# A change to a kernel

A Trainium2 kernel in raw Bass for eight cores. Each change is traced through the code before it is run; then its result is given, and at the end why.

## The inputs

From the reference program:

~~~python
kernel_name = 'mk_early_fusion_d2_tok_img768_r4_0912c6'
~~~

The reference program's inputs, by name, type and shape, before any split over the cores:

~~~text
x: float32 [32, 3, 64, 64]
txt: float32 [32, 77, 192]
L0_tok_W: float32 [192, 768]
L0_tok_b: float32 [192]
L0_attn_qkv_weight: float32 [576, 192]
L0_attn_qkv_bias: float32 [576]
L0_attn_proj_weight: float32 [192, 192]
L0_attn_proj_bias: float32 [192]
L0_ffn_gate_w: float32 [8, 192]
L0_ffn_shared_gate: float32 [2, 768, 192]
L0_ffn_shared_up: float32 [2, 768, 192]
L0_ffn_shared_down: float32 [2, 192, 768]
L0_ffn_routed_gate: float32 [8, 768, 192]
L0_ffn_routed_up: float32 [8, 768, 192]
L0_ffn_routed_down: float32 [8, 192, 768]
L1_attn_W_in: float32 [192, 1548]
L1_attn_conv_w: float32 [4, 1548]
L1_attn_theta_raw: float32 [1, 1, 12, 64, 1]
L1_attn_w_int_raw: float32 [1, 1, 6, 2, 64, 1]
L1_attn_decay_slopes: float32 [12]
L1_attn_score_scale: float32 [12]
L1_attn_score_bias: float32 [12]
L1_attn_phase_scale: float32 [12]
L1_attn_gated_norm_weight: float32 [1536]
L1_attn_W_readout: float32 [12, 128, 384]
L1_attn_W_gate: float32 [192, 1536]
L1_attn_W_out: float32 [2304, 192]
L1_ffn_ln1_g: float32 [192]
L1_ffn_ln1_b: float32 [192]
L1_ffn_qkv_w: float32 [576, 192]
L1_ffn_proj_w: float32 [192, 192]
L1_ffn_proj_b: float32 [192]
L1_ffn_ln2_g: float32 [192]
L1_ffn_ln2_b: float32 [192]
L1_ffn_gate_w: float32 [8, 192]
L1_ffn_gate_b: float32 [8]
L1_ffn_w1: float32 [8, 768, 192]
L1_ffn_b1: float32 [8, 768]
L1_ffn_w2: float32 [8, 192, 768]
L1_ffn_b2: float32 [8, 192]
~~~

## The kernel

This version passes the check below. Parts that the changes do not touch are left out, as marked.

~~~python
from contextlib import ExitStack, contextmanager
import numpy as np
import concourse.bass as bass
from concourse import mybir
F32 = mybir.dt.float32
BF16 = mybir.dt.bfloat16
I32 = mybir.dt.int32
ALU = mybir.AluOpType
ACT = mybir.ActivationFunctionType
X = mybir.AxisListType.X
NCORES = 8
BALL, NP_, NTXT, D = 32, 16, 77, 192
B = BALL // NCORES
L = NP_ + NTXT
T = B * L
TP = 124
TPG = 3
SPG = 4
GT = TP * TPG
G = T // GT
NTILE = T // TP
# ... lines 22 to 24 left out
HID, NE = 768, 8
IC = HID // 128
assert GT == SPG * L and G * GT == T and G == 1
class Core:
    def __init__(self, nc, ctx):
# ... lines 30 to 32 left out
        self.H = self.sb(ctx, "H", [TP, NTILE * D])
# ... lines 34 to 42 left out
        self.PS = ctx.enter_context(nc.psum_tensor("PS", [128, 8, 512], F32))
    def sb(self, ctx, name, shape, dt=F32):
        return ctx.enter_context(self.nc.sbuf_tensor(name, shape, dt))
# ... lines 46 to 58 left out
TTP = BALL * NTXT // NTT
# ... lines 60 to 67 left out
def embed(k, a, loads, mw):
    nc = k.nc
    KC = KP // 128
    with k.phase() as ctx:
# ... lines 72 to 97 left out
        with nc.Block() as block:
            @block.sync
            def _(sp):
# ... lines 101 to 108 left out
                for q in range(B):
                    for row, p, t, n in rows_of(q * L + NP_, NTXT):
                        sp.dma_start(k.H[p:p + n, t * D:(t + 1) * D], a["txt"][q, row:row + n, :]).then_inc(joined, 16)
                sp.wait_ge(ev, 1)
                for q in range(B):
                    for row, p, t, n in rows_of(q * L, NP_):
                        sp.dma_start(k.H[p:p + n, t * D:(t + 1) * D], tok[q * NP_ + row:q * NP_ + row + n, NTT, :]).then_inc(joined, 16)
# ... lines 116 to 123 left out
            def _(v):
# ... lines 125 to 131 left out
                for g, (tiles, p) in enumerate(groups):
                    cols = slice(tiles[0], tiles[-1] + 1)
# ... lines 134 to 147 left out
                    for x in tiles:
                        v.tensor_scalar(tok[0:p, x, :], tok[0:p, x, :], mv[0:p, x, 0:1], rs[0:p, x:x + 1],
                                        ALU.subtract, ALU.mult).then_inc(normed, 1)
# ... lines 151 to 157 left out
            def _(pe):
# ... lines 159 to 165 left out
                for q, (_, p) in enumerate(groups):
                    pe.wait_ge(am_ready, q + 1)
                    pe.transpose(k.PS[:, 4, q * TTP:q * TTP + p], am[0:p, q, 0:128], k.ident[0:p, 0:p])
                    ins = pe.transpose(k.PS[0:D1, 5, q * TTP:q * TTP + p], am[0:p, q, 128:D], k.ident[0:p, 0:p])
                ins.then_inc(turned, 1)
            @block.scalar
            def _(act):
                setup_scalar(act)
                def root(g):
                    tiles, p = groups[g]
                    cols = slice(tiles[0], tiles[-1] + 1)
# ... lines 177 to 181 left out
                for m in range(NPT):
                    act.wait_ge(mm, m + 1)
                    act.activation(tok[:, NTT + m, :], k.PS[:, m, 0:D], ACT.Copy).then_inc(ev, 1)
# ... lines 185 to 187 left out
def layernorm(k, tag, src, keep=None, gain=None, loads=None, add=None):
    nc = k.nc
    with k.phase() as ctx:
        st = k.sb(ctx, tag + "st", [TP, NTILE * 6])
        mv = k.sb(ctx, tag + "mv", [TP, NTILE * 2])
        sd = k.sb(ctx, tag + "sd", [TP, NTILE])
        rs = k.sb(ctx, tag + "rs", [TP, NTILE])
        xt = k.sb(ctx, tag + "xt", [TP, NTILE, D])
# ... lines 196 to 204 left out
        with nc.Block() as block:
# ... lines 206 to 213 left out
            if add:
                @block.gpsimd
                def _(po):
                    po.tensor_tensor(add[0][:, :], add[0][:, :], add[1][:, :], ALU.add)
            @block.vector
            def _(v):
                for t in range(NTILE):
                    v.bn_stats(st[:, t * 6:(t + 1) * 6], src[:, t * D:(t + 1) * D]).then_inc(stats, 1)
                v.wait_ge(stats, NTILE)
                for t in range(NTILE):
# ... lines 224 to 227 left out
                for t in range(NTILE):
                    dst = xt[:, t, :] if keep is None else keep[:, t * D:(t + 1) * D]
                    v.tensor_scalar(dst, src[:, t * D:(t + 1) * D], mv[:, t * 2:t * 2 + 1],
                                    rs[:, t:t + 1], ALU.subtract, ALU.mult).then_inc(xt_ready, 1)
            @block.tensor
            def _(pe):
                if keep is not None:
                    return
                for j in range(NTILE):
                    pe.wait_ge(xt_ready, j + 1)
                    pe.transpose(k.PS[:, 0, j * TP:(j + 1) * TP], xt[:, j, 0:128], k.ident[0:TP, 0:TP])
                    ins = pe.transpose(k.PS[0:D1, 1, j * TP:(j + 1) * TP], xt[:, j, 128:D], k.ident[0:TP, 0:TP])
                ins.then_inc(turned, 1)
            @block.scalar
            def _(act):
                act.wait_ge(aggr, NTILE)
# ... lines 244 to 250 left out
                for c, (dst, n) in enumerate(((k.x0, 128), (k.x1, D1))):
                    dst = dst[0:n, :]
                    if gain:
                        act.activation(dst, k.PS[0:n, c, 0:GT], ACT.Identity,
                                       scale=gb[0:n, 2 * c:2 * c + 1], bias=gb[0:n, 2 * c + 1:2 * c + 2])
                    else:
                        act.activation(dst, k.PS[0:n, c, 0:GT], ACT.Copy)
class AttentionWeights:
    def __init__(self, k, ctx, tag, w, proj):
        cols = w.shape[1]
        self.w0 = k.sb(ctx, tag + "w0", [128, cols])
        self.w1 = k.sb(ctx, tag + "w1", [128, cols])
        self.p0 = k.sb(ctx, tag + "p0", [128, D])
        self.p1 = k.sb(ctx, tag + "p1", [128, D])
        self.loads = [(self.w0[:, :], w[0:128, :]), (self.w1[:, :], w[128:256, :]), (self.p0[:, :], proj[0:128, :]),
                      (self.p1[:, :], proj[128:256, :])]
        self.w_in = nc_sem(k, tag + "w_in")
# ... lines 268 to 274 stand in the diff
    WQK = 2 * NC * 128
    WC = WQK + D
    VA = HD + 1
    RING = 4
    with k.phase() as ctx:
        w0, w1, p0, p1 = aw.w0, aw.w1, aw.p0, aw.p1
        kbd, vo = k.kbd, k.vo
        qT = k.sb(ctx, tag + "qT", [128, NC, GT])
        P = k.sb(ctx, tag + "P", [L, RING, 4, L])
        PT = k.sb(ctx, tag + "PT", [L, RING, 4, L])
        mx = k.sb(ctx, tag + "mx", [L, RING, 4])
        rz = k.sb(ctx, tag + "rz", [L, 2, HEADS])
        o = k.sb(ctx, tag + "o", [L, 2, HEADS, HD])
        oT0 = k.sb(ctx, tag + "oT0", [128, GT])
        oT1 = k.sb(ctx, tag + "oT1", [128, GT])
        sm = k.sb(ctx, tag + "sm", [128, 16])
        names = ("smooth_max", "smooth_ln", "smooth_sum", "smooth_exp", "smooth_cs", "smooth_inv", "smoothed",
# ... lines 292 to 295 left out
        SB, KB, TB, TO, OB = (0, 1, 2), (3, 4, 5), (4, 5), 3, (6, 7)
        def after(e, sem, count):
            if count > 0:
                e.wait_ge(s[sem], count)
        def ready(e):
            e.wait_ge(aw.w_in, 16 * len(aw.loads))
            if smooth:
                e.wait_ge(s["smoothed"], 4)
        def scores_of(n):
            return k.PS[0:L, SB[n % len(SB)], 0:4 * L].rearrange("p (j l) -> p j l", j=4)
        def values_of(u):
            return k.PS[0:L, OB[u // 2], (u % 2) * D:(u % 2 + 1) * D]
        def result_of(u):
            return k.PS[0:L, OB[u % 2], 0:HEADS * VA]
        with nc.Block() as block:
            @block.sync
            def _(sp):
                if sync_work:
                    sync_work(sp)
            @block.gpsimd
            def _(po):
                po.memset(oT1[D1:128, :], 0.0).then_inc(s["rows_set"], 1)
                po.wait_ge(s["rows_set"], 1)
# ... lines 319 to 324 stand in the diff
                if smooth:
                    v.wait_ge(aw.w_in, 16 * len(aw.loads))
                    for c, (ww, n) in enumerate(((w0, 128), (w1, D1))):
                        v.tensor_reduce(sm[0:n, 2 + c:3 + c], ww[0:n, :], X, ALU.max, apply_absolute_value=True).then_inc(s["smooth_max"], 1)
                    v.wait_ge(s["smooth_ln"], 4)
                    for c, n in enumerate((128, D1)):
                        v.tensor_scalar(sm[0:n, 6 + c:7 + c], sm[0:n, 6 + c:7 + c], -0.65, None, ALU.mult).then_inc(s["smooth_sum"], 1)
                    v.wait_ge(s["smooth_sum"], 2)
                    for c, n in enumerate((128, D1)):
                        v.scalar_tensor_tensor(sm[0:n, 8 + c:9 + c], sm[0:n, 4 + c:5 + c], 0.35, sm[0:n, 6 + c:7 + c],
                                               ALU.mult, ALU.add).then_inc(s["smooth_sum"], 1)
                    v.wait_ge(s["smooth_exp"], 2)
                    for c, n in enumerate((128, D1)):
                        v.tensor_scalar(sm[0:n, 10 + c:11 + c], sm[0:n, 10 + c:11 + c], 4.0 / 3.0, None, ALU.mult).then_inc(s["smooth_cs"], 1)
                    v.wait_ge(s["smooth_cs"], 2)
# ... lines 340 to 346 left out
                    for c, (xx, ww, n) in enumerate(((k.x0, w0, 128), (k.x1, w1, D1))):
                        v.tensor_scalar(ww[0:n, :], ww[0:n, :], sm[0:n, 12 + c:13 + c], None, ALU.mult).then_inc(s["smoothed"], 1)
                        v.tensor_scalar(xx[0:n, :], xx[0:n, :], sm[0:n, 14 + c:15 + c], None, ALU.mult).then_inc(s["smoothed"], 1)
                ready(v)
                def keep_k(c):
                    v.wait_ge(s["k_mm"], c + 1)
                    for j in (2, 3):
                        r = slice(32 * j, 32 * j + 32)
                        src = k.PS[r, KB[c], 0:GT].rearrange("p (s l) -> p s l", s=SPG)
                        ins = v.tensor_copy(kbd[r, c, :, j, :], src)
                    ins.then_inc(s["k_ev_v"], 1)
                def shift(n):
# ... lines 359 to 363 left out
                    v.tensor_tensor(P[:, h, :, :], scores_of(n), mx[:, h, :].unsqueeze(2).to_broadcast([L, 4, L]),
                                    ALU.subtract).then_inc(s["s_free"], 1)
                def keep_v(u):
                    v.wait_ge(s["v_mm"], 2 * (u // 2 + 1))
                    v.tensor_copy(vo[:, u, :, 0:HD], values_of(u).rearrange("p (h d) -> p h d", d=HD)).then_inc(s["v_ev"], 1)
                def normalise(u):
                    h = u % 2
                    v.wait_ge(s["o_mm"], NC * (u + 1))
                    oo = result_of(u).rearrange("p (h d) -> p h d", d=VA)
                    v.reciprocal(rz[:, h, :], oo[:, :, HD]).then_inc(s["rz_ready"], 1)
                    v.wait_ge(s["rz_ready"], u + 1)
                    after(v, "o_turned", u - 1)
                    v.tensor_tensor(o[:, h, :, :], oo[:, :, 0:HD], rz[:, h, :].unsqueeze(2).to_broadcast([L, HEADS, HD]),
                                    ALU.mult).then_inc(s["o_ready"], 1)
                for c in range(NC):
                    keep_k(c)
                for u in range(SPG):
                    keep_v(u)
                for n in range(NU):
# ... lines 383 to 390 stand in the diff
                    r = resid[:, j * D:(j + 1) * D]
                    v.tensor_tensor(r, k.PS[0:TP, SB[j], 0:D], r, ALU.add)
            @block.scalar
            def _(act):
                if smooth:
                    act.wait_ge(s["smooth_max"], 2)
                    for c, n in enumerate((128, D1)):
                        for q, src in ((0, k.gmax), (2, sm[:, 2:4])):
                            act.activation(sm[0:n, 4 + q + c:5 + q + c], src[0:n, c:c + 1], ACT.Ln).then_inc(s["smooth_ln"], 1)
                    act.wait_ge(s["smooth_sum"], 4)
                    for c, n in enumerate((128, D1)):
                        act.activation(sm[0:n, 10 + c:11 + c], sm[0:n, 8 + c:9 + c], ACT.Exp).then_inc(s["smooth_exp"], 1)
                ready(act)
                act.preload_act_table(ACT.Exp)
                def keep_q(c):
                    act.wait_ge(s["q_mm"], c + 1)
                    act.activation(qT[:, c, :], k.PS[:, SB[c], 0:GT], ACT.Copy).then_inc(s["q_ev"], 1)
                def keep_k(c):
                    act.wait_ge(s["k_mm"], c + 1)
                    for j in (0, 1):
                        r = slice(32 * j, 32 * j + 32)
                        src = k.PS[r, KB[c], 0:GT].rearrange("p (s l) -> p s l", s=SPG)
                        ins = act.activation(kbd[r, c, :, j, :], src, ACT.Copy)
                    ins.then_inc(s["k_ev_a"], 1)
# ... lines 415 to 418 left out
                def turned_p(n):
                    act.wait_ge(s["p_turned"], n + 1)
                    after(act, "o_mm", n - RING + 1)
                    act.activation(PT[:, n % RING, :, :], k.PS[0:L, TB[n % 2], 0:4 * L].rearrange("p (j l) -> p j l", j=4),
                                   ACT.Copy).then_inc(s["pt_ready"], 1)
                def turned_out(u):
                    act.wait_ge(s["o_turned"], u + 1)
                    act.activation(oT0[:, u * L:(u + 1) * L], k.PS[:, TO, 0:L], ACT.Copy)
                    act.activation(oT1[0:D1, u * L:(u + 1) * L], k.PS[0:D1, TO, L:2 * L], ACT.Copy).then_inc(s["ot_ready"], 1)
# ... lines 428 to 440 left out
            def _(pe):
                ready(pe)
                def q_or_k(half, c):
                    wc = slice((half * NC + c) * 128, (half * NC + c + 1) * 128)
                    y = k.PS[:, (SB, KB)[half][c], 0:GT]
                    pe.matmul(y, w0[:, wc], k.x0[:, :], start=True, stop=False)
                    pe.matmul(y, w1[:, wc], k.x1[:, :], start=False, stop=True).then_inc(s[("q_mm", "k_mm")[half]], 1)
                def values(u):
                    t = slice(u * L, (u + 1) * L)
# ... lines 450 to 460 left out
                def turn(n):
# ... lines 462 to 466 left out
                    for j in range(4):
                        ins = pe.transpose(k.PS[0:L, TB[n % 2], j * L:(j + 1) * L], P[:, n % RING, j, :], k.ident[0:L, 0:L])
                    ins.then_inc(s["p_turned"], 1)
                def weigh(n):
# ... lines 471 to 474 left out
                    for j in range(4):
                        hd = 4 * c + j
                        ins = pe.matmul(result_of(u)[:, hd * VA:(hd + 1) * VA], PT[:, n % RING, j, :], vo[:, u, hd, :],
                                        start=True, stop=True)
                    ins.then_inc(s["o_mm"], 1)
# ... lines 480 to 500 left out
                def project(j):
                    pe.wait_ge(s["ot_ready"], ((j + 1) * TP - 1) // L + 1)
                    t = slice(j * TP, (j + 1) * TP)
# ... lines 504 to 514 left out
SLOTS = 3
class ExpertBuffers:
    def __init__(self, k, ctx, tag, up, down, n_up, gate, gate_b=None):
# ... lines 518 to 521 left out
        self.f0 = k.sb(ctx, tag + "f0", [128, SLOTS, n_up])
        self.f1 = k.sb(ctx, tag + "f1", [128, SLOTS, n_up])
        self.fd = k.sb(ctx, tag + "fd", [128, SLOTS, IC * D])
        self.ul, self.rl = (k.sb(ctx, tag + n, [128, SLOTS, n_up], BF16) for n in ("ul", "rl"))
        self.dl = k.sb(ctx, tag + "dl", [128, SLOTS, IC * D], BF16)
        self.w_in = [nc_sem(k, tag + f"w_in{h}") for h in range(SLOTS)]
        self.up_low = nc_sem(k, tag + "up_low")
        self.down_low = nc_sem(k, tag + "down_low")
# ... lines 530 to 532 left out
        self.gbias = k.sb(ctx, tag + "gbias", [TP, NE])
        self.gate_in = nc_sem(k, tag + "gate_in")
        self.n_gate = 2 + (gate_b is not None)
    def load_gate(self, sp):
        sp.dma_start(self.g0[:, :], self.gate[0:128, :]).then_inc(self.gate_in, 16)
        sp.dma_start(self.g1[:, :], self.gate[128:D, :]).then_inc(self.gate_in, 16)
        if self.gate_b is not None:
            sp.dma_start(self.gbias[:, :], self.gate_b.to_broadcast([TP, NE])).then_inc(self.gate_in, 16)
    N_LOADS = 4
    def load(self, sp, e):
        h = e % SLOTS
        for dst, src in ((self.f0[:, h, :], self.up[e, 0:128, :]),
                         (self.f1[0:D1, h, :], self.up[e, 128:D, :]),
                         (self.f1[D1:2 * D1, h, :], self.up[e, 128:D, :]),
                         (self.fd[:, h, :].rearrange("p (c n) -> p c n", n=D),
                          self.down[e].rearrange("(c p) n -> p c n", p=128))):
# ... lines 549 to 567 stand in the diff
    def __init__(self, k, ctx, tag, cw, on_softmax, eb, b2=None, n_cols=NE):
        self.k, self.cw, self.on_softmax, self.eb, self.b2 = k, cw, on_softmax, eb, b2
        self.cwv = cw[:, :].rearrange("p (t e) -> p t e", e=n_cols)
        self.n_cols = n_cols
        self.lg, self.pr, self.key, self.cand, self.oh1, self.oh2, self.rank = (
            k.sb(ctx, tag + n, [TP, NTILE, NE]) for n in ("lg", "pr", "key", "cand", "oh1", "oh2", "rank"))
        self.r1 = k.sb(ctx, tag + "r1", [TP, 8, NTILE])
        self.l_mm = k.sem(ctx, tag + "l_mm")
        self.l_ready = k.sem(ctx, tag + "l_ready")
        self.shifted = k.sem(ctx, tag + "shifted")
        self.exp_ready = k.sem(ctx, tag + "exp_ready")
        self.step = k.sem(ctx, tag + "step")
        self.x_high = k.sem(ctx, tag + "x_high")
        self.x_low = k.sem(ctx, tag + "x_low")
        self.done = 0
        if b2 is not None:
            self.b2s = k.sb(ctx, tag + "b2s", [NTILE * NE, NTILE, D])
            self.cwT = k.sb(ctx, tag + "cwT", [NTILE * NE, TP])
# ... lines 586 to 590 left out
            self.b_added = k.sem(ctx, tag + "b_added")
    BANK = 7
    def over(self, n):
        return self.r1[:, n, :].unsqueeze(2).to_broadcast([TP, NTILE, NE])
# ... lines 595 to 597 left out
    def logits(self, pe):
        k, eb = self.k, self.eb
        pe.wait_ge(eb.gate_in, 16 * eb.n_gate)
        for t in range(NTILE):
            y = k.PS[0:TP, self.BANK, t * NE:(t + 1) * NE]
            c = slice(t * TP, (t + 1) * TP)
            pe.matmul(y, k.x0[:, c], eb.g0[:, :], start=True, stop=False)
            ins = pe.matmul(y, k.x1[0:D1, c], eb.g1[:, :], start=False, stop=True)
        ins.then_inc(self.l_mm, 1)
    def turn_weights(self, pe):
        pe.wait_ge(self.cw_ready, 1)
        pe.transpose(self.k.PS[0:NTILE * NE, self.BANK, 0:TP], self.cw[:, :],
                     self.k.ident[0:TP, 0:TP]).then_inc(self.cw_turned, 1)
    def biases(self, pe, t):
# ... lines 612 to 614 left out
        else:
            pe.wait_ge(self.b_added, t)
        pe.matmul(self.k.PS[0:TP, self.BANK, 0:D], self.cwT[:, :], self.b2s[:, t, :], start=True, stop=True).then_inc(self.b_mm, 1)
    def scalar(self, act):
        k, eb = self.k, self.eb
        act.activation(eb.xh[:, :], k.x0[:, :], ACT.Copy).then_inc(self.x_high, 1)
        act.activation(eb.xr[0:D1, :], k.x1[0:D1, :], ACT.Copy).then_inc(self.x_high, 1)
        act.preload_act_table(ACT.Exp)
        act.wait_ge(self.l_mm, 1)
        act.activation(self.lg[:, :, :], k.PS[0:TP, self.BANK, 0:NTILE * NE].rearrange("p (t e) -> p t e", e=NE),
                       ACT.Copy).then_inc(self.l_ready, 1)
        act.wait_ge(self.shifted, 1)
        act.activation(self.pr[:, :, :], self.pr[:, :, :], ACT.Exp).then_inc(self.exp_ready, 1)
    def turned_weights(self, act):
        act.wait_ge(self.cw_turned, 1)
        act.activation(self.cwT[:, :], self.k.PS[0:NTILE * NE, self.BANK, 0:TP], ACT.Copy).then_inc(self.cwT_ready, 1)
    def after(self, v, ins):
        self.done += 1
        ins.then_inc(self.step, 1)
        v.wait_ge(self.step, self.done)
    def shift(self, v):
        k, eb, lg = self.k, self.eb, self.lg
        for e in range(NE):
            ins = v.memset(self.rank[:, :, e], float(NE - e))
        self.after(v, ins)
# ... lines 640 to 642 left out
        v.tensor_tensor(eb.xl[:, :], k.x0[:, :], eb.xh[:, :], ALU.subtract).then_inc(self.x_low, 1)
        v.tensor_tensor(eb.xr[D1:2 * D1, :], k.x1[0:D1, :], eb.xr[0:D1, :], ALU.subtract).then_inc(self.x_low, 1)
        v.wait_ge(self.l_ready, 1)
        if eb.gate_b is not None:
            v.wait_ge(eb.gate_in, 16 * eb.n_gate)
            self.after(v, v.tensor_tensor(lg[:, :, :], lg[:, :, :], eb.gbias[:, :].unsqueeze(1).to_broadcast([TP, NTILE, NE]), ALU.add))
        self.after(v, v.tensor_reduce(self.r1[:, 0, :], lg[:, :, :], X, ALU.max))
        v.tensor_tensor(self.pr[:, :, :], lg[:, :, :], self.over(0), ALU.subtract).then_inc(self.shifted, 1)
    def normalise(self, v):
        v.wait_ge(self.exp_ready, 1)
        if self.on_softmax:
            self.after(v, v.tensor_reduce(self.r1[:, 1, :], self.pr[:, :, :], X, ALU.add))
            self.after(v, v.reciprocal(self.r1[:, 2, :], self.r1[:, 1, :]))
            self.after(v, v.tensor_tensor(self.pr[:, :, :], self.pr[:, :, :], self.over(2), ALU.mult))
    def best(self, v, n):
        cand, oh = self.cand, (self.oh1, self.oh2)[n]
        src = self.pr if self.on_softmax else self.lg
        if n == 1:
            self.after(v, v.scalar_tensor_tensor(self.key[:, :, :], self.oh1[:, :, :], -1e30, src[:, :, :], ALU.mult, ALU.add))
# ... lines 662 to 664 left out
        self.after(v, v.tensor_tensor(cand[:, :, :], cand[:, :, :], self.rank[:, :, :], ALU.mult))
        self.after(v, v.tensor_reduce(self.r1[:, 4, :], cand[:, :, :], X, ALU.max))
        self.after(v, v.tensor_tensor(oh[:, :, :], cand[:, :, :], self.over(4), ALU.is_equal))
    def weights(self, v):
        pr, oh1, r1 = self.pr, self.oh1, self.r1
        self.after(v, v.tensor_tensor(oh1[:, :, :], oh1[:, :, :], self.oh2[:, :, :], ALU.add))
        self.after(v, v.tensor_tensor(pr[:, :, :], pr[:, :, :], oh1[:, :, :], ALU.mult))
        self.after(v, v.tensor_reduce(r1[:, 5, :], pr[:, :, :], X, ALU.add))
        if self.on_softmax:
            self.after(v, v.tensor_scalar(r1[:, 5, :], r1[:, 5, :], 1e-8, None, ALU.add))
        self.after(v, v.reciprocal(r1[:, 6, :], r1[:, 5, :]))
        self.after(v, v.tensor_tensor(self.cwv[:, :, 0:NE], pr[:, :, :], self.over(6), ALU.mult))
        if self.b2 is not None:
            v.sem_inc(self.cw_ready, 1)
    def add_biases(self, v, t):
        v.wait_ge(self.b_mm, t + 1)
        r = self.k.H[:, t * D:(t + 1) * D]
        v.tensor_tensor(r, self.k.PS[0:TP, self.BANK, 0:D], r, ALU.add).then_inc(self.b_added, 1)
def experts(k, tag, cw, n_exp, eb, gated, on_softmax, b1=None, b2=None, sync_more=None, pool_more=None):
    nc = k.nc
    NQ = 2 if gated else 1
# ... lines 686 to 698 stand in the diff
        up_mm = k.sem(ctx, tag + "up_mm")
        act_ready = k.sem(ctx, tag + "act_ready")
        hf_ready = k.sem(ctx, tag + "hf_ready")
        hi_ready = k.sem(ctx, tag + "hi_ready")
        lo_ready = k.sem(ctx, tag + "lo_ready")
        down_mm = k.sem(ctx, tag + "down_mm")
        y_added = k.sem(ctx, tag + "y_added")
        def after(e, sem, count):
            if count > 0:
                e.wait_ge(sem, count)
        with nc.Block() as block:
            @block.sync
            def _(sp):
                router.load(sp)
                if b1 is not None:
                    sp.dma_start(b1s[:, :], b1).then_inc(b1_in, 16)
                for e in range(SLOTS, n_exp):
                    sp.wait_ge(down_mm, (e - SLOTS + 1) * IC)
                    eb.load(sp, e)
                    if sync_more and 4 <= e < 8:
                        sync_more(sp, e - 4)
# ... lines 720 to 728 stand in the diff
                    n = e * IC + c
                    h = e % SLOTS
                    if n == 0:
                        pe.wait_ge(router.x_high, 2)
                        pe.wait_ge(router.x_low, 2)
# ... lines 734 to 744 stand in the diff
                        pe.matmul(y, rh, xr[:, :], start=False, stop=False)
                        ins = pe.matmul(y, rl[:, h, w], xr[:, :], start=False, stop=True)
                    ins.then_inc(up_mm, 1)
                def second(e, c):
                    n = e * IC + c
                    h = e % SLOTS
                    pe.wait_ge(lo_ready, n + 1)
                    if c == 0:
                        pe.wait_ge(eb.down_low, e + 1)
                    w = slice(c * D, (c + 1) * D)
# ... lines 755 to 766 stand in the diff
                for n, (e, c) in enumerate(steps):
                    first(e, c)
                    if b2 is not None and e == 1 and c < IC - 1:
                        if c == 0:
                            router.turn_weights(pe)
                        elif c >= 2:
                            router.biases(pe, c - 2)
                    if n >= LAG:
                        second(*steps[n - LAG])
                for e, c in steps[-LAG:]:
                    second(e, c)
            @block.scalar
            def _(act):
                router.scalar(act)
                if b1 is not None:
                    act.wait_ge(b1_in, 16)
                act.preload_act_table(ACT.Silu if gated else ACT.Gelu)
# ... lines 784 to 824 stand in the diff
                            elif c in (2, 3):
                                router.best(v, c - 2)
# ... lines 827 to 840 stand in the diff
NZ = 1 + NKC + 2 * NQC
KS = 4
EX = 3 * HH
MAXLEN = 1024
KV_AT = (1, 2, 3, 4, 5, 6)
Q_AT = ((7, 8), (9, 10), (11, 12))
assert len(KV_AT) == NKC == 6 and len(Q_AT) == NQC and NZ == 13
def heads_of(c):
    return 4 * (c // 2) + c % 2, 4 * (c // 2) + 2 + c % 2
PART = 32
class MixerWeights:
    def __init__(self, k, ctx, tag, a):
        sb = lambda n, shape: k.sb(ctx, tag + n, shape)
        self.wi0 = sb("wi0", [128, NZ * 128])
        self.wi1 = sb("wi1", [128, NZ * 128])
# ... lines 856 to 877 left out
        self.w_in = nc_sem(k, tag + "w_in")
# ... lines 879 to 883 left out
    def load_part(self, sp, part):
        for dst, src in (self.readout_loads, self.out_loads, self.in_loads, self.gate_loads)[part]:
            sp.dma_start(dst, src).then_inc(self.readout_in if part == 0 else self.w_in, 16)
    def scale(self, po):
        po.wait_ge(self.readout_in, 16 * len(self.readout_loads))
        po.tensor_copy(self.sel3[:, :, :].rearrange("p c n -> p (c n)"), self.sel[:, :])
        for hd in range(KH):
# ... lines 891 to 893 left out
            for a, b in val:
                po.tensor_scalar(self.wr[:, hd, a:b], self.wr[:, hd, a:b], self.nw[:, hd:hd + 1], 0.5, ALU.mult, ALU.mult)
            for a, b in gate:
                po.tensor_scalar(self.wr[:, hd, a:b], self.wr[:, hd, a:b], self.nw[:, hd:hd + 1], None, ALU.mult)
def mixer_setup(k, ctx, mw):
# ... lines 899 to 912 left out
    def vector(v):
        v.memset(mw.halfpi[:, :], float(np.pi / 2))
        v.wait_ge(s["par_a"], 3)
        v.tensor_scalar(par[:, 0, :], par[:, 0, :], -2.999, -0.001, ALU.mult, ALU.add).then_inc(s["par_v"], 1)
        v.tensor_scalar(par[:, 3, :], par[:, 1, :], 1e-6, None, ALU.add).then_inc(s["par_v"], 1)
        v.scalar_tensor_tensor(hp[:, 6:7], hp[:, 2:3], 0.0, hp[:, 5:6], ALU.max, ALU.add).then_inc(s["par_v"], 1)
        v.wait_ge(s["par_v"], 3)
        v.reciprocal(par[:, 3, :], par[:, 3, :]).then_inc(s["par_v"], 1)
        v.tensor_scalar(hp[:, 7:8], hp[:, 6:7], -1.0, None, ALU.mult).then_inc(s["tw_ready"], 1)
        v.wait_ge(s["par_v"], 4)
        v.scalar_tensor_tensor(par[:, 1, :], par[:, 1, :], float(HH) ** -0.5, par[:, 3, :], ALU.mult, ALU.mult).then_inc(s["par_v"], 1)
        v.wait_ge(s["par_v"], 5)
        v.tensor_tensor(par[:, 3, :], par[:, 0, :], par[:, 2, :], ALU.mult).then_inc(s["par_ready"], 1)
    return scalar, vector
def memory_mixer(k, tag, mw):
    nc = k.nc
    NWO = 3 * NKC
    with k.phase() as ctx:
# ... lines 931 to 945 left out
        sg = k.sb(ctx, tag + "sg", [128, 3, 2, GT])
# ... lines 947 to 955 left out
        def after(e, sem, count):
            if count > 0:
                e.wait_ge(s[sem], count)
        def loaded(e):
            e.wait_ge(mw.w_in, 16 * len(mw.loads))
        with nc.Block() as block:
            @block.tensor
            def _(pe):
                loaded(pe)
                def conv(m):
                    after(pe, "z_taken", m - len(CB) + 1)
                    wc = slice(m * 128, (m + 1) * 128)
# ... lines 968 to 980 left out
                def gate(c, i):
# ... lines 982 to 984 left out
                    wc = slice(hd * 128, (hd + 1) * 128)
# ... lines 986 to 1002 left out
                def out_product(c, q):
                    pe.wait_ge(s["y_ready"], 4 * c + (1, 3, 4)[q])
                    n = 3 * c + q
                    for j in range(TPG):
                        t = slice(j * TP, (j + 1) * TP)
                        y = y0[:, c % 2, q, t] if q < 2 else y1[:, c % 2, t]
                        ins = pe.matmul(out_tile(j), y, wo[:, n, :], start=(n == 0 and j != 1), stop=(n == NWO - 1 and j != 0))
                    ins.then_inc(s["wo_mm"], 1)
# ... lines 1011 to 1038 left out
            def _(act):
                loaded(act)
                def tap(m):
                    n = KH if m == 0 else 128
                    act.wait_ge(s["z_mm"], m + 1)
                    act.activation(z[0:n, m, :], k.PS[0:n, CB[m % len(CB)], 0:GT], ACT.Copy, scale=cwt[0:n, m, KS - 1:KS]).then_inc(s["tap_a"], 1)
                def silu(m):
                    n = KH if m == 0 else 128
                    act.wait_ge(s["z_taken"], m + 1)
                    act.activation(z[0:n, m, :], z[0:n, m, :], ACT.Silu).then_inc(s["z_ready" if m <= NKC else "q_ready"], 1)
# ... lines 1049 to 1058 left out
                def norm_scale(c):
                    after(act, "run_ready", c - 1)
                    act.wait_ge(s["i_mm"], c + 1)
                    act.activation(cc[:, c % 2, :], k.PS[:, BI, 0:GT], ACT.Copy, scale=par[:, 1, c:c + 1]).then_inc(s["cc_ready"], 1)
                def gate(c, i):
# ... lines 1064 to 1066 left out
                    act.activation(sg[:, c % 3, i, :], k.PS[:, GB[n % 2], 0:GT], ACT.Silu).then_inc(s["g_ready"], 1)
# ... lines 1068 to 1077 left out
                def rest_tanh(n):
                    act.wait_ge(s["ro_mm"], 3 * n + 3)
                    after(act, "y_ready", 2 * (n - 2) + 2)
                    gr, vr = (slice(64, 128), slice(0, 64)) if n % 2 == 0 else (slice(0, 64), slice(64, 128))
# ... lines 1082 to 1114 left out
                act.preload_act_table(ACT.Silu)
# ... lines 1116 to 1145 left out
            def _(v):
                loaded(v)
                def taps(m):
# ... lines 1149 to 1152 left out
                    for q in range(1, KS):
                        ins = v.scalar_tensor_tensor(zs[:, :, q:L], ps[:, :, 0:L - q], cwt[0:n, m, KS - 1 - q:KS - q], zs[:, :, q:L],
                                                     ALU.mult, ALU.add)
                        if q < KS - 1:
                            ins.then_inc(s["tap_v"], 1)
                            v.wait_ge(s["tap_v"], 2 * m + q)
                    ins.then_inc(s["z_taken"], 1)
                def weights():
                    v.wait_ge(s["sp_ready"], 1)
                    v.scalar_tensor_tensor(st[:, :], st[:, :], 0.0, sa[:, :], ALU.max, ALU.add).then_inc(s["sp_v"], 1)
                    v.wait_ge(s["sp_v"], 1)
                    v.tensor_tensor(st[:, :], st[:, :], tw[:, :], ALU.mult).then_inc(s["sp_v"], 1)
# ... lines 1165 to 1167 left out
                    v.tensor_tensor_scan(pd[:, :], mask[0:KH, :], pw[:, :], 0.0, ALU.mult, ALU.add).then_inc(s["id_v"], 1)
# ... lines 1169 to 1172 left out
                def split_sums():
                    rest = rn[PART:PART + KH, :]
                    high, mid, low = (parts[q * PART:q * PART + KH, 1, :] for q in range(3))
                    v.wait_ge(s["parts_set"], 1)
                    v.wait_ge(s["id_ready"], 1)
                    v.tensor_copy(high, pd[:, :]).then_inc(s["sum_parts_v"], 1)
                    v.wait_ge(s["sum_parts_v"], 1)
                    v.tensor_tensor(rest, pd[:, :], high, ALU.subtract).then_inc(s["sum_parts_v"], 1)
# ... lines 1181 to 1183 left out
                    v.tensor_tensor(low, rest, mid, ALU.subtract).then_inc(s["sum_parts_ready"], 1)
                def weighted(c):
                    after(v, "rot_ready", c - 1)
                    v.wait_ge(s["w_mm"], c + 1)
                    v.tensor_tensor(kvw[:, c % 2, :], z[:, KV_AT[c], :], k.PS[:, BW, 0:GT], ALU.mult).then_inc(s["kvw_ready"], 1)
                def phase(c):
# ... lines 1190 to 1192 left out
                    v.scalar_tensor_tensor(a, a, 1.0, r[:, c, :], ALU.add, ALU.mult).then_inc(s["newton"], 1)
                    v.wait_ge(s["newton"], c * 2 + 1)
                    v.scalar_tensor_tensor(a, a, 2.0, r[:, c, :], ALU.subtract, ALU.mult).then_inc(s["newton"], 1)
                    v.wait_ge(s["newton"], c * 2 + 2)
                    after(v, "rot_ready", c - 1)
                    v.scalar_tensor_tensor(cs[:, c % 2, 1, :], z[:, KV_AT[c], :], par[:, 3, c:c + 1], a, ALU.mult, ALU.mult).then_inc(s["phi_ready"], 1)
                def running(c):
                    p = c % 2
                    v.wait_ge(s["rot_ready"], c + 1)
                    for h in range(2):
                        v.tensor_tensor_scan(ri[:, p, h, :], mask[:, :], ri[:, p, h, :], 0.0, ALU.mult, ALU.add).then_inc(s["run_v"], 1)
                    v.wait_ge(s["cc_ready"], c + 1)
                    v.wait_ge(s["run_v"], c * 2 + 2)
                    v.tensor_tensor(ri[:, p, :, :], ri[:, p, :, :], cc[:, p, :].unsqueeze(1).to_broadcast([128, 2, GT]), ALU.mult).then_inc(s["run_ready"], 1)
                def match(c):
                    p = c % 2
                    v.wait_ge(s["prod_ready"], c + 1)
                    for i, hd in enumerate(heads_of(c)):
                        w = slice(64 * i, 64 * i + 64)
                        v.tensor_tensor(f[0:64, hd, :], ma[w, p, 0, :], mb[w, p, 1, :], ALU.add)
                        v.tensor_tensor(f[64:128, hd, :], ma[w, p, 1, :], mb[w, p, 0, :], ALU.subtract).then_inc(s["f_ready"], 1)
                def gated(c):
                    v.wait_ge(s["g_ready"], 2 * c + 2)
                    for i, hd in enumerate(heads_of(c)):
                        v.wait_ge(s["f_ready"], 2 * c + i + 1)
                        ins = v.tensor_tensor(f[:, hd, :], f[:, hd, :], sg[:, c % 3, i, :], ALU.mult)
                    ins.then_inc(s["h_ready"], 1)
                def values(n):
# ... lines 1221 to 1223 left out
                    v.scalar_tensor_tensor(y0[:, c % 2, i, :], t0[:, i, :], 1.0, k.PS[:, RO[(3 * n) % len(RO)], 0:GT], ALU.add, ALU.mult).then_inc(s["y_ready"], 1)
                def rest(n):
# ... lines 1226 to 1228 left out
                    vr = slice(0, 64) if i == 0 else slice(64, 128)
                    v.scalar_tensor_tensor(y1[vr, c % 2, :], t1[vr, :], 1.0, k.PS[vr, RO[(3 * n + 2) % len(RO)], 0:GT], ALU.add, ALU.mult).then_inc(s["y_ready"], 1)
# ... lines 1231 to 1235 left out
                for c in range(NKC):
# ... lines 1237 to 1243 left out
                    if c >= 2:
                        match(c - 2)
                        gated(c - 2)
                running(NKC - 1)
                for c in range(NKC - 2, NKC):
                    match(c)
                    gated(c)
# ... lines 1251 to 1256 left out
                for j in range(TPG):
                    h = k.H[:, j * D:(j + 1) * D]
                    v.tensor_tensor(h, out_tile(j), h, ALU.add)
            @block.gpsimd
            def _(po):
                loaded(po)
                po.memset(parts[:, :, :], 0.0).then_inc(s["parts_set"], 1)
                def split_weights():
                    rest = mb[PART:PART + KH, 0, 0, :]
                    high, mid, low = (parts[q * PART:q * PART + KH, 0, :] for q in range(3))
                    po.wait_ge(s["parts_set"], 1)
                    po.wait_ge(s["pw_ready"], 1)
                    po.tensor_copy(high, pw[:, :]).then_inc(s["parts_v"], 1)
                    po.wait_ge(s["parts_v"], 1)
                    po.tensor_tensor(rest, pw[:, :], high, ALU.subtract).then_inc(s["parts_v"], 1)
# ... lines 1272 to 1274 left out
                    po.tensor_tensor(low, rest, mid, ALU.subtract).then_inc(s["parts_ready"], 1)
                    po.wait_ge(s["parts_ready"], 1)
                def rotate(c):
# ... lines 1278 to 1281 left out
                    po.tensor_tensor(ri[:, p, :, :], cs[:, p, :, :], kvw[:, p, :].unsqueeze(1).to_broadcast([128, 2, GT]), ALU.mult).then_inc(s["rot_ready"], 1)
                def products(c):
# ... lines 1284 to 1288 left out
                    for m, q in ((ma, 0), (mb, 1)):
                        qq = z[:, Q_AT[c // 2][q], :].unsqueeze(1).to_broadcast([128, 2, GT])
                        ins = po.tensor_tensor(m[:, p, :, :], ri[:, p, :, :], qq, ALU.mult)
                    ins.then_inc(s["prod_ready"], 1)
# ... lines 1293 to 1299 left out
                for n in range(KH):
                    hd = heads_of(n // 2)[n % 2]
                    po.tensor_tensor(f[:, hd, :], f[:, hd, :], rs[:, :], ALU.mult).then_inc(s["hn_ready"], 1)
def program(nc, a, out):
    with ExitStack() as ctx:
        k = Core(nc, ctx)
        mw = MixerWeights(k, ctx, "mm_", a)
        with ExitStack() as part:
            eb = ExpertBuffers(k, part, "ex1_", a["ex1_up"], a["ex1_down"], 2 * HID, a["rt1_gate"])
            cw = k.sb(part, "cw1", [TP, NTILE * (NE + 2)])
            aw = AttentionWeights(k, part, "at1_", a["at1_w"], a["at1_proj"])
            def first_loads(sp):
                aw.load(sp)
                eb.load_gate(sp)
                for e in range(SLOTS):
# ... lines 1315 to 1324 stand in the diff
        memory_mixer(k, "mm_", mw)
        with ExitStack() as part:
            k.Zr = k.sb(part, "Zr", [TP, NTILE * D])
            aw = AttentionWeights(k, part, "at2_", a["at2_w"], a["at2_proj"])
            eb = ExpertBuffers(k, part, "ex2_", a["ex2_up"], a["ex2_down"], HID, a["rt2_gate"], a["rt2_gate_b"])
            cw = k.sb(part, "cw2", [TP, NTILE * NE])
            def second_loads(sp):
                eb.load_gate(sp)
                for e in range(SLOTS):
# ... lines 1334 to 1343 stand in the diff
def store(k, out):
    nc = k.nc
    with k.phase() as ctx:
        with nc.Block() as block:
            @block.sync
            def _(sp):
                sp.dma_start(out.rearrange("b l d -> (b l) d").rearrange("(t p) d -> p t d", p=TP),
                             k.H[:, :].rearrange("p (t d) -> p t d", d=D)).then_inc(k.stored, 16)
                sp.wait_ge(k.stored, 16)
def layout(x):
    def col(v, n=1):
        return v.reshape(-1, n)
    def heads32(w):
        p = np.zeros((HEADS, 32) + w.shape[1:], w.dtype)
        p[:, 0:HD] = w.reshape((HEADS, HD) + w.shape[1:])
# ... lines 1359 to 1423 left out
    a["ex2_b1"] = x["L1_ffn_b1"].reshape(NE * IC, 128).T
    a["ex2_down"] = x["L1_ffn_w2"].transpose(0, 2, 1)
    half = NTILE
    a["ex2_b2"] = np.zeros((half, NE, half, D), np.float32)
    for t in range(half):
        a["ex2_b2"][t, :, t] = x["L1_ffn_b2"]
    a["ex2_b2"] = a["ex2_b2"].reshape(half * NE, half, D)
# ... lines 1431 to 1440 left out
    for core in range(NCORES):
# ... lines 1442 to 1450 left out
~~~

## The check

Each version is built for the chip and then run in the instruction-level simulator with its race detector on. The run must end, and the outputs must be finite and agree with the reference within bounds. A version can fail by a data race, a semaphore race, a deadlock, NaN or inf, wrong values, a read of memory that it has not written, or a refusal by the build. The simulator fills memory that was never written with NaN and refuses most reads of bytes that still belong to an earlier tile. The race detector takes semaphore waits and drains, with what follows from them, as order. Queue order serves between TensorE's matmuls and transposes, except in the row-tile case below; on another engine it does not order a compute instruction's write after an earlier compute instruction's read, whatever the distance. It also counts as data races, when nothing orders them, two engines on one PSUM bank and 32-partition quadrant, reads included; two matmuls from different row tiles of one tiling mode into one bank and quadrant; and two Pool instructions in which different Q7 cores both read or both write the same 16 partitions, the cores being counted from each operand's start partition. A wait on an engine's compute instruction covers its earlier compute instructions. Most reads of SBUF or PSUM bytes last written under another tensor's name are refused, padding included.

## Change 1, to the kernel above

~~~diff
--- before.py
+++ after.py
@@ -268,7 +268,7 @@
     def load(self, sp):
         for dst, src in self.loads:
             sp.dma_start(dst, src).then_inc(self.w_in, 16)
-def attention(k, tag, resid, aw, smooth=False, sync_work=None, pool_work=None, vector_work=None):
+def attention(k, tag, resid, aw, smooth=False, sync_work=None, pool_work=None):
     nc = k.nc
     NC = HEADS // 4
     NU = SPG * NC
@@ -319,6 +319,8 @@
                 po.memset(oT1[D1:D1 + 1, :], 1.0).then_inc(s["ones_set"], 1)
                 po.wait_ge(s["ones_set"], 1)
                 if pool_work:
+                    if smooth:
+                        po.wait_ge(s["smoothed"], 4)
                     pool_work(po)
             @block.vector
             def _(v):
@@ -383,8 +385,6 @@
                     shift(n)
                     if n >= 5 and n % NC == 2:
                         normalise(n // NC - 1)
-                if vector_work:
-                    vector_work(v)
                 normalise(SPG - 1)
                 for j in range(TPG):
                     v.wait_ge(s["y_mm"], j + 1)
@@ -549,19 +549,13 @@
             sp.dma_start(dst, src).then_inc(self.w_in[h], 16)
     def high(self, full, h, cols):
         return full[:, h, cols].bitcast(BF16)[:, 1::2]
-    def low_up(self, po, e):
+    def low(self, po, e):
         h = e % SLOTS
         every = slice(0, self.n_up)
         po.wait_ge(self.w_in[h], 16 * self.N_LOADS * (e // SLOTS + 1))
         po.tensor_tensor(self.ul[:, h, :], self.f0[:, h, :], self.high(self.f0, h, every), ALU.subtract)
         po.tensor_tensor(self.rl[:, h, :], self.f1[:, h, :], self.high(self.f1, h, every), ALU.subtract).then_inc(self.up_low, 1)
-    def first_low_down(self, v):
-        for e in range(SLOTS - 1):
-            self.low_down(v, e)
-    def low_down(self, v, e):
-        h = e % SLOTS
-        v.wait_ge(self.w_in[h], 16 * self.N_LOADS * (e // SLOTS + 1))
-        v.tensor_tensor(self.dl[:, h, :], self.fd[:, h, :], self.high(self.fd, h, slice(0, IC * D)), ALU.subtract).then_inc(self.down_low, 1)
+        po.tensor_tensor(self.dl[:, h, :], self.fd[:, h, :], self.high(self.fd, h, slice(0, IC * D)), ALU.subtract).then_inc(self.down_low, 1)
 def nc_sem(k, name):
     return k.nc.alloc_semaphore(name)
 class Router:
@@ -686,13 +680,19 @@
     LAG = 2
     NB = 3
     NCW = cw.shape[1] // NTILE
-    assert IC % 2 == 0 and IC % NB == 0
+    GATE = (0, 1)
+    UP = (2, 3) if gated else (0, 1, 2)
+    DOWN = ((4, 5), (6, 7 if gated else 3))
+    assert IC % NB == 0
+    def up_bank(n):
+        return k.PS[:, UP[n % len(UP)], 0:GT]
+    def down_tile(e, j):
+        return k.PS[0:TP, DOWN[e % 2][j // 2], (j % 2) * D:(j % 2 + 1) * D]
     with k.phase() as ctx:
         xh, xl, xr, f0, f1, fd, ul, rl, dl = eb.xh, eb.xl, eb.xr, eb.f0, eb.f1, eb.fd, eb.ul, eb.rl, eb.dl
         router = Router(k, ctx, tag + "rt_", cw, on_softmax, eb, b2, NCW)
         b1s = k.sb(ctx, tag + "b1s", [128, n_exp * IC])
         sg = k.sb(ctx, tag + "sg", [128, 2, GT])
-        hf = k.sb(ctx, tag + "hf", [128, 2, GT])
         hi = k.sb(ctx, tag + "hi", [128, NB, GT], BF16)
         lo = k.sb(ctx, tag + "lo", [128, NB, GT], BF16)
         b1_in = k.sem(ctx, tag + "b1_in")
@@ -720,9 +720,9 @@
             @block.gpsimd
             def _(po):
                 for e in range(SLOTS, n_exp):
-                    eb.low_up(po, e)
-                    if pool_more and e == 7:
-                        pool_more(po)
+                    eb.low(po, e)
+                if pool_more:
+                    pool_more(po)
             @block.tensor
             def _(pe):
                 def first(e, c):
@@ -734,11 +734,13 @@
                     if c == 0:
                         pe.wait_ge(eb.w_in[h], 16 * eb.N_LOADS * (e // SLOTS + 1))
                         pe.wait_ge(eb.up_low, e + 1)
-                    after(pe, hf_ready, n - 1)
+                    if gated:
+                        after(pe, act_ready, n - 1)
+                    after(pe, lo_ready, n - len(UP) + 1)
                     for q in range(NQ):
                         w = slice(q * HID + c * 128, q * HID + (c + 1) * 128)
                         uh, rh = eb.high(f0, h, w), eb.high(f1, h, w)
-                        y = k.PS[:, 2 * (c % 2) + q, 0:GT]
+                        y = k.PS[:, GATE[n % 2], 0:GT] if q < NQ - 1 else up_bank(n)
                         pe.matmul(y, uh, xh[:, :], start=True, stop=False)
                         pe.matmul(y, uh, xl[:, :], start=False, stop=False)
                         pe.matmul(y, ul[:, h, w], xh[:, :], start=False, stop=False)
@@ -755,12 +757,12 @@
                     dh = eb.high(fd, h, w)
                     for j in range(TPG):
                         if c == 0:
-                            after(pe, y_added, (e - 1) * TPG + j + 1)
-                        y = k.PS[0:TP, 4 + j, 0:D]
+                            after(pe, y_added, (e - 2) * TPG + (2, 2, 3)[j])
+                        y = down_tile(e, j)
                         t = slice(j * TP, (j + 1) * TP)
-                        pe.matmul(y, hi[:, c % NB, t], dh, start=(c == 0), stop=False)
+                        pe.matmul(y, hi[:, c % NB, t], dh, start=(c == 0 and j != 1), stop=False)
                         pe.matmul(y, hi[:, c % NB, t], dl[:, h, w], start=False, stop=False)
-                        ins = pe.matmul(y, lo[:, c % NB, t], dh, start=False, stop=(c == IC - 1))
+                        ins = pe.matmul(y, lo[:, c % NB, t], dh, start=False, stop=(c == IC - 1 and j != 0))
                     ins.then_inc(down_mm, 1)
                 steps = [(e, c) for e in range(n_exp) for c in range(IC)]
                 router.logits(pe)
@@ -784,41 +786,34 @@
                 for e in range(n_exp):
                     for c in range(IC):
                         n = e * IC + c
-                        bank = 2 * (c % 2)
                         act.wait_ge(up_mm, n + 1)
                         if gated:
                             after(act, hf_ready, n - 1)
-                            act.activation(sg[:, c % 2, :], k.PS[:, bank, 0:GT], ACT.Silu).then_inc(act_ready, 1)
+                            act.activation(sg[:, n % 2, :], k.PS[:, GATE[n % 2], 0:GT], ACT.Silu).then_inc(act_ready, 1)
                         else:
-                            after(act, lo_ready, n - 1)
-                            act.activation(hf[:, c % 2, :], k.PS[:, bank, 0:GT], ACT.Gelu,
+                            act.activation(up_bank(n), up_bank(n), ACT.Gelu,
                                            bias=b1s[:, e * IC + c:e * IC + c + 1]).then_inc(hf_ready, 1)
                         if b2 is not None and n == IC:
                             router.turned_weights(act)
                         act.wait_ge(hf_ready, n + 1)
                         after(act, down_mm, n - NB + 1)
-                        act.activation(hi[:, c % NB, :], hf[:, c % 2, :], ACT.Copy).then_inc(hi_ready, 1)
+                        act.activation(hi[:, c % NB, :], up_bank(n), ACT.Copy).then_inc(hi_ready, 1)
             @block.vector
             def _(v):
-                def add(e):
+                def add(e, j):
                     v.wait_ge(down_mm, (e + 1) * IC)
                     if b2 is not None and e == 1:
-                        v.wait_ge(router.b_added, NTILE)
-                    for j in range(TPG):
-                        r = k.H[:, j * D:(j + 1) * D]
-                        v.scalar_tensor_tensor(r, k.PS[0:TP, 4 + j, 0:D], cw[:, j * NCW + e:j * NCW + e + 1], r,
-                                               ALU.mult, ALU.add).then_inc(y_added, 1)
+                        v.wait_ge(router.b_added, j + 1)
+                    r = k.H[:, j * D:(j + 1) * D]
+                    v.scalar_tensor_tensor(r, down_tile(e, j), cw[:, j * NCW + e:j * NCW + e + 1], r,
+                                           ALU.mult, ALU.add).then_inc(y_added, 1)
                 router.shift(v)
                 for e in range(n_exp):
                     for c in range(IC):
                         n = e * IC + c
                         if gated:
                             v.wait_ge(act_ready, n + 1)
-                            after(v, lo_ready, n - 1)
-                            v.tensor_tensor(hf[:, c % 2, :], sg[:, c % 2, :], k.PS[:, 2 * (c % 2) + 1, 0:GT],
-                                            ALU.mult).then_inc(hf_ready, 1)
-                        if c == LAG - 1 and e > 0:
-                            add(e - 1)
+                            v.tensor_tensor(up_bank(n), sg[:, n % 2, :], up_bank(n), ALU.mult).then_inc(hf_ready, 1)
                         if e == 0:
                             if c == 1:
                                 router.normalise(v)
@@ -827,14 +822,15 @@
                             elif c == 4:
                                 router.weights(v)
                         if b2 is not None and e == 1 and c >= IC - NTILE:
-                            v.wait_ge(y_added, TPG)
+                            v.wait_ge(y_added, c - IC + NTILE + 1)
                             router.add_biases(v, c - IC + NTILE)
                         v.wait_ge(hi_ready, n + 1)
                         after(v, down_mm, n - NB + 1)
-                        v.tensor_tensor(lo[:, c % NB, :], hf[:, c % 2, :], hi[:, c % NB, :], ALU.subtract).then_inc(lo_ready, 1)
-                        if c == IC - 1 and e + SLOTS - 1 < n_exp:
-                            eb.low_down(v, e + SLOTS - 1)
-                add(n_exp - 1)
+                        v.tensor_tensor(lo[:, c % NB, :], up_bank(n), hi[:, c % NB, :], ALU.subtract).then_inc(lo_ready, 1)
+                        if e > 0 and 2 <= c < 2 + TPG:
+                            add(e - 1, c - 2)
+                for j in range(TPG):
+                    add(n_exp - 1, j)
 KH, KQ, HH = 12, 6, 64
 NKC = KH // 2
 NQC = KQ // 2
@@ -1315,10 +1311,10 @@
                     eb.load(sp, e)
             def first_low(po):
                 for e in range(SLOTS):
-                    eb.low_up(po, e)
+                    eb.low(po, e)
             embed(k, a, first_loads, mw)
             layernorm(k, "ln1_", k.H)
-            attention(k, "at1_", k.H, aw, smooth=True, pool_work=first_low, vector_work=eb.first_low_down)
+            attention(k, "at1_", k.H, aw, smooth=True, pool_work=first_low)
             layernorm(k, "ln2_", k.H)
             experts(k, "ex1_", cw, NE + 2, eb, True, True, sync_more=mw.load_part, pool_more=mw.scale)
         layernorm(k, "ln3_", k.H)
@@ -1334,10 +1330,10 @@
                     eb.load(sp, e)
             def second_low(po):
                 for e in range(SLOTS):
-                    eb.low_up(po, e)
+                    eb.low(po, e)
             layernorm(k, "ln4_", k.H, keep=k.Zr, loads=aw.load)
             layernorm(k, "ln5_", k.Zr, gain=(a["ln1_g"], a["ln1_b"]))
-            attention(k, "at2_", k.Zr, aw, sync_work=second_loads, pool_work=second_low, vector_work=eb.first_low_down)
+            attention(k, "at2_", k.Zr, aw, sync_work=second_loads, pool_work=second_low)
             layernorm(k, "ln6_", k.Zr, gain=(a["ln2_g"], a["ln2_b"]), add=(k.H, k.Zr))
             experts(k, "ex2_", cw, NE, eb, False, False, b1=a["ex2_b1"], b2=a["ex2_b2"])
         store(k, out)
~~~

### Trace

1. The diff, hunk by hunk.
 - `attention` drops `vector_work`; Pool gains `po.wait_ge(s["smoothed"], 4)` under `smooth`; Vector drops its call before `normalise(SPG - 1)`.
 - `low_up` becomes `low`, which now also writes `dl` and increments `down_low` on Pool; both `low_down` helpers go.
 - `experts` gets `GATE`, `UP`, `DOWN`, `up_bank` and `down_tile`, and `hf` is removed from SBUF.
 - Pool calls `eb.low`; `pool_more` moves behind the loop.
 - `first` waits on `act_ready` and `lo_ready`, with new banks; `second` gets a new `y_added` threshold and new start/stop flags.
 - Scalar writes Gelu in place in PSUM, or Silu from `GATE`; `hi` reads `up_bank(n)`.
 - Vector's `add` handles one tile, at c = 2, 3, 4 of the next expert, with new `b_added` and `y_added` thresholds; `lo` reads PSUM.
 - `program` calls the renamed functions.

2. Pool's new `smoothed` wait. Vector makes four increments (two loop trips, two each). Does that chain need Pool? The printed links go through `smooth_max`, `smooth_ln`, `smooth_sum`, `smooth_exp`, `smooth_cs` and `aw.w_in`; Pool's `rows_set` and `ones_set` precede its wait anyway. Lines 340 to 346 are left out. No printed cycle exists.

3. `down_low` counts. The attention block runs `low` for e = 0, 1, 2, giving 3; the experts' Pool loop runs e = 3 upward. `second` waits for e + 1, so expert 2 needs 3 and expert 9 needs 10. Both helpers previously on Vector are gone, so nothing is counted twice.

4. Slot reuse for `dl`, expert 3, slot 0. `sp.wait_ge(down_mm, (e - SLOTS + 1) * IC)` is 6, all of expert 0's `second` products. Only then do the DMAs raise `w_in[0]` from 64 to 128, and `low(3)` waits for 128. So expert 0's reads of `dl` and `ul` are finished. In the other direction, the DMA overwrites `fd` slot 0, which Pool read in `low(0)`; `second(0,0)` waited on `down_low`, so `down_mm` at 6 covers that read. Pool operands are SBUF only and start at partition 0, as the engine requires.

5. `pool_more` after the loop. `scale` waits on `readout_in`, raised by part 0, which sync issues at e = 4. Nothing in the printed experts block waits on `scale`, and its users come in later blocks. It is merely later.

6. PSUM map. Gated: gate 0, 1; up 2, 3; down (4, 5) and (6, 7). Non-gated: up 0, 1, 2; down (4, 5) and (6, 3). `Router.BANK` is 7. Gated logits also live in bank 7, and expert 1's tile 2 goes there. Is the Scalar read of the logits finished? `second(1,0)` waits `lo_ready` 7; Vector passed `l_ready` in `shift` before any `lo`. Ordered. Non-gated biases keep bank 7 to themselves.

7. Gated up path. `first(n)` waits `act_ready` n - 1, hence Silu n - 2 has read `GATE[n % 2]`, and `lo_ready` n - 1, hence `lo(n-2)` has finished with `UP[n % 2]`. Trip n = 2: 1 and 1. Trip n = 59: 58 and 58. Vector multiplies `sg` by the bank into the same bank, one PSUM input, fp32 out; `hf_ready` releases Scalar's `hi` read, and `hi_ready` releases Vector's `lo` read. Vector's read after its own write passes through that chain. `sg[n % 2]` is rewritten after `hf_ready` n - 1, so product n - 2 is finished.

8. Non-gated up path. `first(n)` waits `lo_ready` n - 2, so `lo(n-3)` is complete and bank n % 3 is free. Gelu writes fp32 in place and increments `hf_ready`; Scalar itself waits n + 1 before the copy. With `start=True` on the next group, the Trainium skill's PSUM page states that the bits are cleared and the data overwritten, so values left by Scalar do no harm.

9. Does tightening the ring deadlock? For gated `first(8)`, `lo(6)` is needed: `hi_ready` 7 and `down_mm` 4. PE has by then queued `second(5)`, reaching 6. `hi(6)` needs `down_mm` 4 as well. At step 8 Vector runs `add(0,0)` after `lo(8)`, needing `down_mm` 6, already queued before `first(8)`. Biases: `biases(pe, 1)` after `first(1,3)` needs `b_added` 1; Vector reaches `add_biases(0)` at c = 3 before that step's `hi_ready` wait, with `y_added` 1 from c = 2 and `b_mm` 1 from PE's previous trip. The circle does not close.

10. Down accumulation. Tiles 0 and 1 share bank 4 at columns 0 to 191 and 192 to 383. At c = 0 only tile 0 of that pair starts, clearing the whole bank; tile 1's first matmul finds clear bits and overwrites. This is the first idiom on the skill's PSUM page, with disjoint columns. Tile 2 starts in its own bank. Later chunks have no start, so sums survive.

11. Down reuse. Expert 2: thresholds 2, 2, 3. Tile 0's clear of bank 4 waits until both tiles of expert 0 were read; bank 5 waits for the third. Expert 9: 23, 23, 24, matching experts 0 to 7 being added. Experts 0 and 1 get thresholds of at most 0, and those banks are first used there. While Vector reads expert e - 1, PE fills the other pair.

12. The riskiest change: `add(e, j)` reads `H` written by `add(e-1, j)` on Vector, and PE no longer holds expert e behind `y_added` of e - 1. Is there still an order? `add(e-1, 2)` sits at c = 4 of expert e, ahead of `lo` at c = 5. `second(e,5)` waits `lo_ready` 6e + 6, which covers Vector's earlier instructions, and `add(e)` waits `down_mm` 6(e + 1). Thus the earlier adds are complete. For the tail, e = 9 gives `lo_ready` 60 and `down_mm` 60.

13. Biases on `H`. `add_biases(t)` waits `y_added` t + 1 at c = 3, 4, 5; adds 0, 1, 2 run at c = 2, 3, 4, so each is already issued. `add(1, j)` waits `b_added` j + 1. Both orders are explicit.

14. `hi` and `lo` slots: c % 3 equals n % 3 as IC is 6, and both writers wait `down_mm` n - 2, covering `second(n-3)`. Removing `hf` shrinks SBUF. Every PSUM column read was written by a matmul of the same step.

15. Forecast: nothing traced fails. The riskiest access is the `H` update across experts, closed by `pe.wait_ge(lo_ready, n + 1)` followed by `v.wait_ge(down_mm, (e + 1) * IC)`. The remaining doubt is in the lines left out.

Verdict before the run: it passes the check (chance of passing: 88 in 100).

### Result

The version passed the check. It also gave the right result on a Trainium2 chip.

## Why change 1 passed

A near version failed with a data race:

~~~text
PsumBankConflict: PSUM bank conflict (core 0): DVE READ(PS) and the earlier PE WRITE(PS) both use PSUM bank 5, partitions 0-31, and nothing orders them: the earlier instruction is PE instruction #366 and engine DVE is only synchronized with PE instructions through #338.
Prior Instruction I-1343 :  PE Matmult out=[dt.float32@PS_set+2752:[[4096, 124], [1, 192]]] in=[dt.bfloat16@ex1_fd_set+2689:[[6912, 128], [2, 192]], dt.bfloat16@ex1_lo_set+620:[[1116, 128], [1, 124]]] start_tensor_calc=False stop_tensor_calc=False tile_size=(128, 128) tile_position=(0, 0)  update:S[ex1_down_mm]++1
[cut]
~~~

From that version to this one (the hunks that bear on the fault; 2 others are left out):

~~~diff
--- before.py
+++ after.py
@@ -682,11 +682,11 @@
     NCW = cw.shape[1] // NTILE
     GATE = (0, 1)
-    UP = (2, 3, Router.BANK) if gated else (0, 1, 2, 3)
+    UP = (2, 3) if gated else (0, 1, 2)
+    DOWN = ((4, 5), (6, 7 if gated else 3))
     assert IC % NB == 0
     def up_bank(n):
         return k.PS[:, UP[n % len(UP)], 0:GT]
     def down_tile(e, j):
-        bank, half = ((4, 0), (4, 1), (5, 0), (6, 0), (6, 1), (5, 1))[e % 2 * TPG + j]
-        return k.PS[0:TP, bank, half * D:(half + 1) * D]
+        return k.PS[0:TP, DOWN[e % 2][j // 2], (j % 2) * D:(j % 2 + 1) * D]
     with k.phase() as ctx:
         xh, xl, xr, f0, f1, fd, ul, rl, dl = eb.xh, eb.xl, eb.xr, eb.f0, eb.f1, eb.fd, eb.ul, eb.rl, eb.dl
@@ -760,5 +758,5 @@
                     for j in range(TPG):
                         if c == 0:
-                            after(pe, y_added, (e - 2) * TPG + j + 1)
+                            after(pe, y_added, (e - 2) * TPG + (2, 2, 3)[j])
                         y = down_tile(e, j)
                         t = slice(j * TP, (j + 1) * TP)
@@ -803,12 +801,11 @@
             @block.vector
             def _(v):
-                def add(e):
+                def add(e, j):
                     v.wait_ge(down_mm, (e + 1) * IC)
                     if b2 is not None and e == 1:
-                        v.wait_ge(router.b_added, NTILE)
-                    for j in range(TPG):
-                        r = k.H[:, j * D:(j + 1) * D]
-                        v.scalar_tensor_tensor(r, down_tile(e, j), cw[:, j * NCW + e:j * NCW + e + 1], r,
-                                               ALU.mult, ALU.add).then_inc(y_added, 1)
+                        v.wait_ge(router.b_added, j + 1)
+                    r = k.H[:, j * D:(j + 1) * D]
+                    v.scalar_tensor_tensor(r, down_tile(e, j), cw[:, j * NCW + e:j * NCW + e + 1], r,
+                                           ALU.mult, ALU.add).then_inc(y_added, 1)
                 router.shift(v)
                 for e in range(n_exp):
@@ -818,6 +815,4 @@
                             v.wait_ge(act_ready, n + 1)
                             v.tensor_tensor(up_bank(n), sg[:, n % 2, :], up_bank(n), ALU.mult).then_inc(hf_ready, 1)
-                        if c == LAG and e > 0:
-                            add(e - 1)
                         if e == 0:
                             if c == 1:
~~~

It could most easily have broken in the double-buffered down products, where PE fills expert e's tiles while Vector still adds expert e - 1's. For expert 1, `after(pe, y_added, (e - 2) * TPG + (2, 2, 3)[j])` gives at most 0, so no `y_added` wait holds PE back. Safety rests on `DOWN = ((4, 5), (6, 7 if gated else 3))`: consecutive experts share no bank.

The near version put tile 2 of even experts in `(5, 0)` and tile 2 of odd experts in `(5, 1)`. Its message names a PE write at PS+2752, which is 5 * 512 + 192: bank 5, second half. The `lo` offset 620 = 372 + 248 is slot 1, tile 2; the `fd` offset gives slot 1, c = 1. So an odd expert, likely expert 1, was writing while Vector, likely in `add(0)` at `c == LAG`, read the other half of bank 5. The check's rule decides it: two engines on one bank and quadrant count as a race, disjoint columns included.

Within a pair, tiles 0 and 1 still share a bank, so both wait for 2 adds; the near version's `j + 1` asked only 1 for tile 0. That alone was not run. `H` is ordered across experts by `lo_ready`, then `down_mm`.

The trace in hindsight. The forecast was right. Step 11 decided it, with the disjoint pairs; steps 10 and 12 close accumulation and the `H` order. Four side remarks are false. Step 4: "start at partition 0, as the engine requires"; the start is no requirement on every Pool operand, since this kernel's Pool also runs `po.memset(oT1[D1:128, :], 0.0)`. Step 6: "Non-gated biases keep bank 7 to themselves"; `logits` and `turn_weights` write `self.BANK` in that block too, and only the up and down tiles stay out of it. Step 11: "those banks are first used there"; in the gated block bank 7 holds the router's logits first, as step 6 itself says and orders. Step 14: "Every PSUM column read was written by a matmul of the same step"; the down tiles gather six steps and are read by `add` in the next expert or at the tail. Step 2 rested partly on left-out lines in the smoothing chain; the pass settles that Pool's new wait ends and that the build accepts the space.

To carry over. When accumulators are double-buffered in PSUM, list the bank of every tile for both parities: two engines on a bank and quadrant shared across parities conflict even at disjoint columns when nothing orders them, and so do the rewrite of one tile and the read of another tile sharing its bank.
